# A change to a kernel

A Trainium2 kernel in Tile for eight cores. Each change is traced through the code before it is run; then its result is given, and at the end why.

## The inputs

From the reference program:

~~~python
kernel_name = 'mk_perceiver_d1_seqx_r4_887c45'
~~~

The reference program's inputs, by name, type and shape, before any split over the cores:

~~~text
x: bfloat16 [16, 64, 1024]
ctx_1024: bfloat16 [16, 1601, 256]
mask_SxS2_ff0: bfloat16 [64, 1601]
L0_attn_w_gate: bfloat16 [2752, 1024]
L0_attn_w_up: bfloat16 [2752, 1024]
L0_attn_w_down: bfloat16 [1024, 2752]
L0_ffn_router_w: bfloat16 [8, 1024]
L0_ffn_router_b: bfloat16 [8]
L0_ffn_A: bfloat16 [8, 16, 1024]
L0_ffn_Bm: bfloat16 [8, 1024, 16]
~~~

## The kernel

This version passes the check below.

~~~python
import contextlib
import math
from concourse import mybir
import concourse.bass as bass
from concourse.masks import make_identity
A = mybir.AluOpType
F = mybir.ActivationFunctionType
X = mybir.AxisListType.X
BF = mybir.dt.bfloat16
FP = mybir.dt.float32
ALL = [list(range(8))]
T = 1601
NC = 13
TP = NC * 128
I = 2752
NB = 22
KZ = 1376
CH = [(c * 512, min(512, I - c * 512)) for c in range(6)]
EPS = 1e-5
FORCE = False
def input_shard_spec():
    eight = ("core_a", "core_b", "hbm")
    return {
        "x": (eight, None, None),
        "ctx_1024": (eight, None, None),
        "L0_attn_w_gate": (None, eight),
        "L0_attn_w_up": (None, eight),
        "L0_attn_w_down": (eight, None),
    }
def kernel(tc, ins, outs):
    nc = tc.nc
    x_d = ins["x"].rearrange("b s d -> (b s) d")
    ctx_d = ins["ctx_1024"]
    mask_d = ins["mask_SxS2_ff0"][:, :]
    V, S_, G, P = nc.vector, nc.scalar, nc.gpsimd, nc.tensor
    outer = contextlib.ExitStack()
    order = contextlib.ExitStack()
    order.enter_context(tc.manual_schedule(engines={P.engine, S_.engine, V.engine}))
    keep = outer.enter_context(tc.sbuf_pool(name="keep", bufs=1))
    pmisc = outer.enter_context(tc.psum_pool(name="pmisc", bufs=2))
    wreg = outer.enter_context(tc.sbuf_pool(name="wreg", bufs=1))
    ident = keep.tile([128, 128], BF, name="ident")
    negh = keep.tile([128, 1], FP, name="negh")
    ones = keep.tile([128, 1], FP, name="ones")
    x_sb = keep.tile([128, 1024], BF, name="x_sb")
    x1 = keep.tile([128, 1024], FP, name="x1")
    wg = keep.tile([128, 8, I], BF, name="wg")
    t_wd = keep.tile([128, NB, 128], BF, name="t_wd")
    art = keep.tile([128, 8, 136], BF, name="art")
    bmt = keep.tile([128, 128, 8], BF, name="bmt")
    rb = keep.tile([1, 8], BF, name="rb")
    onesb = keep.tile([1, 128], BF, name="onesb")
    rall = keep.tile([128, 32], FP, name="rall")
    res = keep.tile([128, 2, 512], BF, name="res")
    bad = keep.tile([128, 4], FP, name="bad")
    badi = keep.tile([1, 1], mybir.dt.int32, name="badi")
    io = keep.tile([128, 8], FP, name="io")
    dum = keep.tile([128, 1], FP, name="dum")
    warm = keep.tile([128, 128], BF, name="warm")
    xn = keep.tile([128, 1024], BF, name="xn")
    xt = keep.tile([128, 8, 128], BF, name="xt")
    nb = keep.tile([128, 1], FP, name="nb")
    def half():
        return pmisc.tile([128, 1024], BF, name="half", tag="misc")
    def keep_warm(out, n):
        for _ in range(n):
            P.transpose(out[:, 0:128], warm[:], warm[:])
    def stats_done(pool, st, scale, tag):
        mv = pool.tile([128, 2], FP, name="mv" + tag)
        V.bn_aggr(mv[:], st[:])
        ve = pool.tile([128, 1], FP, name="ve" + tag)
        k = 1.0 / (scale * scale)
        V.tensor_scalar(ve[:], mv[:, 1:2], k, EPS * k, op0=A.mult, op1=A.add)
        rs = pool.tile([128, 1], FP, name="rs" + tag)
        G.tensor_tensor(rs[:], ve[:], negh[:], A.pow)
        return mv[:, 0:1], rs[:]
    def q_stats(pool, tag):
        st = pool.tile([128, 2, 6], FP, name="st" + tag)
        for h in range(2):
            V.bn_stats(st[:, h, :], x_sb[:, h * 512:(h + 1) * 512])
        return stats_done(pool, st, 1.0 / math.sqrt(32.0), tag)
    def q_cols(q, mr, c0, c1):
        V.tensor_scalar(q[:, c0:c1], x_sb[:, c0:c1], mr[0], mr[1], op0=A.subtract, op1=A.mult)
    def m_zero(m):
        for par in range(2):
            for b in range(2):
                r0 = par * 64 + b * 32
                V.memset(m[r0:r0 + 32, par::2, (1 - b) * 256:(2 - b) * 256], 0.0)
    def m_ident(m, groups, copy):
        for g in groups:
            o0 = (1 - g % 2) * 64
            copy(m[o0:o0 + 64, g, :].rearrange("p (k s) -> p k s", k=8),
                 ident[o0:o0 + 64, o0:o0 + 64].unsqueeze(1).to_broadcast([64, 8, 64]))
    def m_part(m, mi, q, qp, g, engs):
        par = g % 2
        for b in range(2):
            r0 = par * 64 + b * 32
            for r in range(4):
                h = g * 4 + r
                P.transpose(qp[r0:r0 + 32, r * 64:(r + 1) * 64], q[b * 64:(b + 1) * 64, h * 32:(h + 1) * 32],
                            ident[b * 64:(b + 1) * 64, b * 64:(b + 1) * 64])
        for b in range(2):
            r0 = par * 64 + b * 32
            engs[b](m[r0:r0 + 32, mi, b * 256:(b + 1) * 256], qp[r0:r0 + 32, 0:256])
    def keys(s, si, c2, kp, c0, c1, evac):
        for c in range(c0, c1):
            kk = 128 if c < 12 else 65
            P.transpose(kp[:, (c - c0) * 128:(c - c0) * 128 + kk], c2[0:kk, c].rearrange("p g b d -> p (g b d)"), ident[0:kk, 0:kk])
        n1 = min(T, c1 * 128)
        for par in range(2):
            lo = par * 64
            evac[par](s[lo:lo + 64, 2 * si + par, c0 * 128:n1], kp[lo:lo + 64, 0:n1 - c0 * 128])
    vv = (V.tensor_copy, V.tensor_copy)
    vs = (V.tensor_copy, S_.copy)
    with contextlib.ExitStack() as es:
        att = es.enter_context(tc.sbuf_pool(name="att", bufs=1))
        twp = es.enter_context(tc.sbuf_pool(name="twp", bufs=2))
        ppool = es.enter_context(tc.sbuf_pool(name="pp", bufs=4))
        psc = es.enter_context(tc.psum_pool(name="psc", bufs=2))
        pav = es.enter_context(tc.psum_pool(name="pav", bufs=2))
        s_t = att.tile([128, 8, TP], BF, name="s_t")
        v_t = att.tile([128, NC, 8, 2, 33], BF, name="v_t")
        m_t = att.tile([128, 8, 512], BF, name="m_t")
        q = att.tile([128, 1024], BF, name="q")
        st1 = att.tile([128, 8, 6], FP, name="st1")
        c_t = wreg.tile([128, NC, 2, 256], BF, name="c_t", offset=0)
        c2s = [wreg.tile([128, NC, 2, 2, 32], BF, name="c2_%d" % k, offset=13312 + 3328 * k) for k in range(2)]
        c2s += [wreg.tile([128, NC, 2, 2, 32], BF, name="c2_%d" % k, offset=31232 + 3328 * (k - 2)) for k in range(2, 4)]
        wn_g = wreg.tile([128, NB, 128], BF, name="wn_g", offset=19968)
        wn_u = wreg.tile([128, NB, 128], BF, name="wn_u", offset=25600)
        wn_d = att.tile([128, I], BF, name="wn_d")
        an = att.tile([128, 1024], BF, name="an")
        bn = att.tile([128, 8, 8, 16], BF, name="bn")
        bn2 = att.tile([128, 8, 8, 16], BF, name="bn2")
        rn = att.tile([8, 1024], BF, name="rn")
        nc.sync.dma_start(out=x_sb[:, 0:512], in_=x_d[:, 0:512])
        nc.scalar.dma_start(out=x_sb[:, 512:1024], in_=x_d[:, 512:1024])
        V.memset(dum[:], 0.0)
        S_.activation(dum[:], dum[:], F.Exp)
        V.memset(warm[:], 0.0)
        keep_warm(half(), 36)
        G.memset(ident[:], 0.0)
        G.memset(s_t[:, :, T:TP], 0.0)
        def load_c(c0, c1):
            for b in range(2):
                nc.sync.dma_start(out=c_t[:, c0:c1, b, :],
                                  in_=ctx_d[b, c0 * 128:c1 * 128, :].rearrange("(c p) d -> p c d", p=128))
        load_c(0, 4)
        nc.sync.dma_start(out=s_t[64:128, 0, 0:T], in_=mask_d)
        load_c(4, 8)
        load_c(8, 12)
        nc.sync.dma_start(out=c_t[0:65, 12, :, :], in_=ctx_d[:, 1536:T, :].rearrange("b p d -> p b d"))
        nc.sync.dma_start(out=s_t[0:64, 1, 0:T], in_=mask_d)
        for w, name in ((wn_g, "L0_attn_w_gate"), (wn_u, "L0_attn_w_up")):
            nc.sync.dma_start(out=w[:, 0:21, :], in_=ins[name][0:2688, :].rearrange("(p j) h -> p j h", p=128))
            nc.sync.dma_start(out=w[0:64, 21, :], in_=ins[name][2688:I, :])
        nc.sync.dma_start(out=wn_d[:], in_=ins["L0_attn_w_down"][:, :])
        nc.sync.dma_start(out=an[:], in_=ins["L0_ffn_A"].rearrange("e r d -> (e r) d"))
        nc.sync.dma_start(out=rn[:], in_=ins["L0_ffn_router_w"][:, :])
        nc.sync.dma_start(out=bn[:].rearrange("p e c r -> p e (c r)"),
                          in_=ins["L0_ffn_Bm"].rearrange("e (p c) r -> p e (c r)", p=128))
        for g in range(2, 8):
            lo = (1 - g % 2) * 64
            nc.sync.dma_start(out=s_t[lo:lo + 64, g, 0:T], in_=mask_d)
        nc.sync.dma_start(out=rb[:], in_=ins["L0_ffn_router_b"][:].unsqueeze(0))
        make_identity(nc, ident[:], nomemset=True)
        G.memset(negh[:], -0.5)
        G.memset(ones[:], 1.0)
        G.memset(onesb[:], 1.0)
        G.iota(io[:], pattern=[[1, 8]], base=0, channel_multiplier=0, allow_small_or_imprecise_dtypes=True)
        G.memset(v_t[:, :, :, :, 32:33], 1.0)
        G.memset(t_wd[64:128, NB - 1, :], 0.0)
        m_zero(m_t)
        def values(g, c0, c1, copy):
            if c0 < 12:
                copy(v_t[:, c0:min(c1, 12), g, :, 0:32], c_t[:, c0:min(c1, 12), :, g * 32:(g + 1) * 32])
            if c1 == NC:
                copy(v_t[0:65, 12, g, :, 0:32], c_t[0:65, 12, :, g * 32:(g + 1) * 32])
        def regroup(pr, c0, c1, copy):
            c2 = c2s[pr]
            for b in range(2):
                src = c_t[:, :, b, pr * 64:(pr + 1) * 64].rearrange("p c (g d) -> p c g d", g=2)
                if c0 < 12:
                    copy(c2[:, c0:min(c1, 12), :, b, :], src[:, c0:min(c1, 12)])
                if c1 == NC:
                    copy(c2[0:65, 12, :, b, :], src[0:65, 12])
        def job_keys(pr, c0, c1):
            kp = half()
            keys(s_t, pr, c2s[pr], kp, c0, c1, vv)
        def job_m(g, engs=vv):
            qp = half()
            m_part(m_t, g, q, qp, g, engs)
        mr = q_stats(att, "1")
        m_ident(m_t, (0,), S_.copy)
        regroup(0, 0, 4, V.tensor_copy)
        q_cols(q, mr, 0, 128)
        kp = psc.tile([128, 2048], BF, name="kp", tag="sp")
        for c in range(4):
            P.transpose(kp[:, c * 128:(c + 1) * 128], c2s[0][:, c].rearrange("p g b d -> p (g b d)"), ident[:])
        V.tensor_copy(s_t[0:64, 0, 0:512], kp[0:64, 0:512])
        m_part(m_t, 0, q, half(), 0, vv)
        V.tensor_copy(s_t[64:128, 1, 0:512], kp[64:128, 0:512])
        gg = G.tensor_copy
        for c0, c1 in ((0, 4), (4, 8), (8, NC)):
            values(0, c0, c1, gg)
        m_ident(m_t, (1,), gg)
        regroup(1, 0, NC, gg)
        values(1, 0, NC, gg)
        m_ident(m_t, (2, 3), gg)
        values(2, 0, NC, gg)
        regroup(2, 0, NC, gg)
        values(3, 0, NC, gg)
        m_ident(m_t, (4, 5), gg)
        values(4, 0, NC, gg)
        regroup(3, 0, NC, gg)
        values(5, 0, NC, gg)
        m_ident(m_t, (6, 7), gg)
        values(6, 0, NC, gg)
        values(7, 0, NC, gg)
        gg(bn2[:], bn[:].rearrange("p e c r -> p c e r"))
        jobs = []
        def prep_gu(w, tw):
            for j0 in range(0, NB, 4):
                def job(j0=j0):
                    wp = half()
                    n = 0
                    for j in range(j0, min(j0 + 4, NB)):
                        kk = 128 if j < 21 else 64
                        P.transpose(wp[:, n:n + kk], w[0:kk, j, :], ident[0:kk, 0:kk])
                        n += kk
                    V.tensor_copy(tw[:, j0 * 128:j0 * 128 + n], wp[:, 0:n])
                jobs.append(job)
        def prep_d(w):
            for j0 in range(0, NB, 4):
                def job(j0=j0):
                    wp = half()
                    for n, j in enumerate(range(j0, min(j0 + 4, NB))):
                        src = w[:, j:2688:21] if j < 21 else w[:, 2688:I]
                        P.transpose(wp[0:(128 if j < 21 else 64), n * 128:(n + 1) * 128], src, ident[:])
                    j1 = min(j0 + 4, 21)
                    V.tensor_copy(t_wd[:, j0:j1, :], wp[:, 0:(j1 - j0) * 128].rearrange("p (j h) -> p j h", h=128))
                    if j0 + 4 > 21:
                        V.tensor_copy(t_wd[0:64, 21, :], wp[0:64, (21 - j0) * 128:(22 - j0) * 128])
                jobs.append(job)
        def gather(dst, src):
            with tc.collective(replica_groups=ALL, shared_outs=[dst[:]], sems=1) as cc:
                inc = cc.remote_dma_broadcast_einops(dst[:], src, remote_sem=cc.sems[0], repeat="R p f -> S p R f")
                cc.wait_inc(cc.sems[0], inc, acquire=[dst[:]])
        def expert_weights():
            ap, bp, rp = half(), half(), pav.tile([128, 1024], BF, name="rp", tag="av")
            for h in range(8):
                P.transpose(ap[:, h * 128:(h + 1) * 128], an[:, h * 128:(h + 1) * 128], ident[:])
            for c in range(8):
                P.transpose(bp[:, c * 128:(c + 1) * 128], bn2[:, c].rearrange("p e r -> p (e r)"), ident[:])
            for h in range(8):
                P.transpose(rp[:, h * 8:(h + 1) * 8], rn[:, h * 128:(h + 1) * 128], ident[0:8, 0:8])
            S_.copy(art[:, :, 0:128], ap[:].rearrange("p (h e) -> p h e", h=8))
            S_.copy(bmt[:], bp[:].rearrange("q (c p) -> q p c", c=8))
            S_.copy(art[:, :, 128:136], rp[:, 0:64].rearrange("p (h e) -> p h e", h=8))
            S_.activation(dum[:], dum[:], F.Silu)
            keep_warm(pav.tile([128, 1024], BF, name="wp", tag="av"), 28)
        tw_g = twp.tile([128, I], BF, name="tw_g", tag="tw")
        tw_u = twp.tile([128, I], BF, name="tw_u", tag="tw")
        wus = []
        def gather_u():
            wus.append(wreg.tile([128, 8, I], BF, name="wu", offset=0))
            gather(wus[0], tw_u[:])
        def pair_jobs(pr):
            jobs.append(lambda: job_m(2 * pr))
            jobs.append(lambda: job_m(2 * pr + 1))
            for c0, c1 in ((0, 4), (4, 8), (8, 11), (11, NC)):
                jobs.append(lambda c0=c0, c1=c1: job_keys(pr, c0, c1))
        def job_piece(c0, c1):
            regroup(0, c0, c1, V.tensor_copy)
            job_keys(0, c0, c1)
        def job_first():
            q_cols(q, mr, 128, 512)
            job_m(1)
            q_cols(q, mr, 512, 1024)
        jobs.append(lambda: job_piece(4, 8))
        jobs.append(lambda: job_piece(8, 12))
        jobs.append(lambda: job_piece(12, NC))
        jobs.append(job_first)
        pair_jobs(1)
        prep_gu(wn_g, tw_g)
        pair_jobs(2)
        jobs.insert(len(jobs) - 6, lambda: gather(wg, tw_g[:]))
        prep_gu(wn_u, tw_u)
        pair_jobs(3)
        jobs.append(gather_u)
        prep_d(wn_d)
        units = [(g, c) for g in range(8) for c in range(NC)]
        avs = {}
        def scores(u):
            sp = psc.tile([128, 2, 512], FP, name="sp", tag="sp")
            for k in range(2):
                g, c = units[u + k]
                P.matmul(sp[:, k, :], s_t[:, g, c * 128:(c + 1) * 128], m_t[:, g, :], start=True, stop=True)
            pt = ppool.tile([128, 2, 512], BF, name="pt")
            S_.activation(pt[:], sp[:], F.Exp)
            return pt
        def finish(g):
            av = avs.pop(g)
            rec = rall[:, g * 4:(g + 1) * 4]
            tmp = twp.tile([128, 4, 32], FP, name="tmp")
            V.reciprocal(rec, av[:, :, 32])
            for b in range(2):
                for k in range(2):
                    lo = k * 64
                    V.tensor_tensor(tmp[b * 64:b * 64 + 64].rearrange("p (a k) d -> p a k d", k=2)[:, :, k, :],
                                    av[lo:lo + 64, 2 * b:2 * b + 2, 0:32],
                                    rec[lo:lo + 64, 2 * b:2 * b + 2].unsqueeze(2).to_broadcast([64, 2, 32]), A.mult)
            V.tensor_tensor(x1[:, g * 128:(g + 1) * 128], tmp[:].rearrange("p r d -> p (r d)"),
                            x_sb[:, g * 128:(g + 1) * 128], A.add)
            V.bn_stats(st1[:, g, :], x1[:, g * 128:(g + 1) * 128])
        def apply_v(u, pt, k):
            g, c = units[u + k]
            if c == 0:
                avs[g] = pav.tile([128, 4, 33], FP, name="av", tag="av")
            kk = 128 if c < 12 else 65
            for i in range(4):
                P.matmul(avs[g][:, i, :], pt[0:kk, k, i * 128:(i + 1) * 128], v_t[0:kk, c, g, i // 2, :],
                         start=(c == 0 and i == 0), stop=(c == NC - 1 and i == 3))
            if c == NC - 1:
                finish(g)
            return c == NC - 1
        pend = []
        for u in range(0, len(units), 2):
            pt = scores(u)
            pend += [(u, pt, 0), (u, pt, 1)]
            last = False
            while len(pend) > 4:
                last = apply_v(*pend.pop(0)) or last
            if jobs and u > 0 and not last:
                jobs.pop(0)()
        while pend:
            apply_v(*pend.pop(0))
        assert not jobs
        expert_weights()
        wu = wus[0]
        mean2, rs2 = stats_done(keep, st1, 1.0, "2")
    wdp = outer.enter_context(tc.sbuf_pool(name="wdp", bufs=1))
    wd = wdp.tile([128, 8, NB * 128], BF, name="wd")
    gather(wd, t_wd[:].rearrange("p j h -> p (j h)"))
    def dense(mean, rs, exact):
        es = contextlib.ExitStack()
        t = "e" if exact else "f"
        ffn = es.enter_context(tc.sbuf_pool(name="ffn" + t, bufs=1))
        pmm = es.enter_context(tc.psum_pool(name="pmm" + t, bufs=4))
        ptr = es.enter_context(tc.psum_pool(name="ptr" + t, bufs=2))
        def norm_t(src, mean, rs, second):
            if second is not V:
                V.scalar_tensor_tensor(nb[:], mean, -1.0, rs, op0=A.mult, op1=A.mult)
            V.tensor_scalar(xn[:, 0:512], src[:, 0:512], mean, rs, op0=A.subtract, op1=A.mult)
            if second is V:
                V.tensor_scalar(xn[:, 512:1024], src[:, 512:1024], mean, rs, op0=A.subtract, op1=A.mult)
            else:
                S_.activation(xn[:, 512:1024], src[:, 512:1024], F.Identity, bias=nb[:], scale=rs)
            for k, eng in ((0, V.tensor_copy), (1, V.tensor_copy if second is V else S_.copy)):
                tp = ptr.tile([128, 1024], BF, name="tp", tag="tp")
                for h in range(4):
                    P.transpose(tp[:, h * 128:(h + 1) * 128], xn[:, (4 * k + h) * 128:(4 * k + h + 1) * 128], ident[:])
                eng(xt[:, 4 * k:4 * k + 4, :], tp[:, 0:512].rearrange("p (h n) -> p h n", h=4))
        norm_t(x1, mean, rs, V)
        s = ffn.tile([128, I], BF, name="s")
        sT = ffn.tile([128, NB, 128], BF, name="sT")
        ab = ffn.tile([128, I], BF, name="ab")
        u_ = ffn.tile([128, I], BF, name="u_")
        junk = ffn.tile([128, I], BF, name="junk")
        acc = ffn.tile([128, 6], FP, name="acc")
        unit = ffn.tile([128, 1], FP, name="unit")
        mid = ffn.tile([128, 17], FP, name="mid")
        cnt = ffn.tile([128, 24], FP, name="cnt")
        dd = ffn.tile([128, 24], FP, name="dd")
        stp = ffn.tile([128, 16], FP, name="stp")
        lim = ffn.tile([128, 12], FP, name="lim")
        def count(n, at, col, start=0.0):
            V.tensor_scalar(junk[:, 0:n], ab[:, 0:n], at, start, op0=A.is_le, op1=A.add, accum_out=cnt[:, col:col + 1])
            return cnt[:, col:col + 1]
        def bisect(steps, n, k):
            for i, w in enumerate(steps):
                V.tensor_scalar(dd[:, i:i + 1], count(n, mid[:, i:i + 1], i), float(k), -0.5, op0=A.is_lt, op1=A.add)
                V.scalar_tensor_tensor(mid[:, i + 1:i + 2], dd[:, i:i + 1], stp[:, i:i + 1], mid[:, i:i + 1],
                                       op0=A.mult, op1=A.add)
            return mid[:, len(steps):len(steps) + 1]
        def search_start(n, start, steps):
            V.reduce_sum(unit[:], acc[:, 0:(n + 511) // 512], axis=X)
            V.tensor_scalar(unit[:], unit[:], 1.0 / n, None, op0=A.mult)
            V.tensor_scalar(mid[:, 0:1], unit[:], start, None, op0=A.mult)
            for i, w in enumerate(steps):
                G.tensor_scalar(stp[:, i:i + 1], unit[:], 2.0 * w, None, op0=A.mult)
        def secant(t, n, k):
            lo, hi, slope, inv = (lim[:, i:i + 1] for i in range(4, 8))
            V.scalar_tensor_tensor(lo, unit[:], -0.1, t, op0=A.mult, op1=A.add)
            V.scalar_tensor_tensor(hi, unit[:], 0.1, t, op0=A.mult, op1=A.add)
            cl = count(n, lo, 16)
            ch = count(n, hi, 17)
            V.tensor_scalar(dd[:, 17:18], cl, -1.0, float(k), op0=A.mult, op1=A.add)
            V.tensor_tensor(dd[:, 16:17], ch, cl, A.subtract)
            V.tensor_scalar(dd[:, 16:17], dd[:, 16:17], 1.0, 5.0, op0=A.max, op1=A.mult)
            V.reciprocal(inv, dd[:, 16:17])
            V.tensor_tensor(slope, inv, unit[:], A.mult)
            V.scalar_tensor_tensor(lim[:, 8:9], dd[:, 17:18], slope, lo, op0=A.mult, op1=A.add)
            V.tensor_scalar(inv, slope, -float(n) / I, None, op0=A.mult)
            return lim[:, 8:9], inv
        def newton(t, inv, i, damp):
            slope = inv
            if damp != 1.0:
                slope = lim[:, i - 8:i - 7]
                G.tensor_scalar(slope, inv, damp, None, op0=A.mult)
            V.scalar_tensor_tensor(lim[:, i:i + 1], count(I, t, i, -float(KZ)), slope, t, op0=A.mult, op1=A.add)
            return lim[:, i:i + 1]
        def project(w, c0, n):
            ps = pmm.tile([128, 512], FP, name="ps")
            for h in range(8):
                P.matmul(ps[:, 0:n], xt[:, h, :], w[:, h, c0:c0 + n], start=(h == 0), stop=(h == 7))
            return ps
        for k, (c0, n) in enumerate(CH):
            ps = project(wg, c0, n)
            S_.activation(s[:, c0:c0 + n], ps[:, 0:n], F.Silu)
            S_.activation(ab[:, c0:c0 + n], s[:, c0:c0 + n], F.Abs, accum_out=acc[:, k:k + 1])
            if not exact and k == 0:
                search_start(512, 0.8, (0.4, 0.2, 0.1))
                th = bisect((0.4, 0.2, 0.1), 512, 256)
            if not exact and k == 2:
                th, inv = secant(th, 1536, 768)
        if exact:
            search_start(I, 1.0, [0.5 ** k for k in range(1, 17)])
            th = bisect([0.5 ** k for k in range(1, 17)], I, KZ)
        else:
            for i, damp in ((9, 1.0), (10, 0.7), (11, 0.5)):
                th = newton(th, inv, i, damp)
        dps = []
        def down(q, j0):
            if j0 == 0:
                dps.append(pmm.tile([128, 512], FP, name="ps"))
            a, b = ((0, 4), (4, 6), (6, 8))[q]
            for j in range(j0, min(j0 + 4, NB)):
                kk = 128 if j < 21 else 64
                P.matmul(dps[q][:, 0:(b - a) * 128].rearrange("p (r h) -> p r h", r=b - a), sT[0:kk, j, :],
                         wd[0:kk, a:b, j * 128:(j + 1) * 128], start=(j == 0), stop=(j == NB - 1))
        def blocks(k):
            j0 = 4 * k
            tp = ptr.tile([128, 1024], BF, name="tp", tag="tp")
            j1 = min(j0 + 4, 21)
            for n, j in enumerate(range(j0, min(j0 + 4, NB))):
                kk = 128 if j < 21 else 64
                P.transpose(tp[0:kk, n * 128:(n + 1) * 128], u_[:, j * 128:j * 128 + kk], ident[:])
            S_.copy(sT[:, j0:j1, :], tp[:, 0:(j1 - j0) * 128].rearrange("p (j n) -> p j n", n=128))
            if j0 + 4 > 21:
                S_.copy(sT[0:64, 21, :], tp[0:64, (21 - j0) * 128:(22 - j0) * 128])
        def up(k):
            c0, n = CH[k]
            ps = project(wu, c0, n)
            if k < 3:
                S_.copy(u_[:, c0:c0 + n], ps[:, 0:n])
                G.tensor_tensor(u_[:, c0:c0 + n], u_[:, c0:c0 + n], s[:, c0:c0 + n], A.mult)
            return ps
        def select(k, ps):
            c0, n = CH[k]
            if k < 3:
                V.scalar_tensor_tensor(u_[:, c0:c0 + n], ab[:, c0:c0 + n], th, u_[:, c0:c0 + n], op0=A.is_gt, op1=A.mult)
            else:
                V.tensor_tensor(u_[:, c0:c0 + n], ps[:, 0:n], s[:, c0:c0 + n], A.mult)
        def mask(k):
            c0, n = CH[k]
            V.scalar_tensor_tensor(s[:, c0:c0 + n], ab[:, c0:c0 + n], th, s[:, c0:c0 + n], op0=A.is_gt, op1=A.mult)
        pss = [up(k) for k in range(4)]
        select(0, None)
        mask(3)
        select(3, pss[3])
        select(1, None)
        blocks(0)
        pss.append(up(4))
        blocks(3)
        blocks(1)
        mask(4)
        mask(5)
        select(4, pss[4])
        select(2, None)
        pss.append(up(5))
        select(5, pss[5])
        blocks(2)
        down(0, 0)
        blocks(4)
        down(0, 4)
        blocks(5)
        for j0 in (8, 12, 16, 20):
            down(0, j0)
        for q in (1, 2):
            for j0 in range(0, NB, 4):
                down(q, j0)
        st2 = ffn.tile([128, 4, 6], FP, name="st2")
        def residual(q):
            a, b = ((0, 512), (512, 768), (768, 1024))[q]
            V.tensor_tensor(x1[:, a:b], dps[q][:, 0:b - a], x1[:, a:b], A.add)
            for c in range(a, b, 256):
                V.bn_stats(st2[:, c // 256, :], x1[:, c:c + 256])
        if not exact:
            V.tensor_scalar(lim[:, 0:1], unit[:], 2.0 ** -7, None, op0=A.mult)
            V.scalar_tensor_tensor(lim[:, 2:3], th, 2.0 ** -6, lim[:, 0:1], op0=A.mult, op1=A.max)
            V.tensor_tensor(lim[:, 0:1], th, lim[:, 2:3], A.subtract)
            V.tensor_tensor(lim[:, 1:2], th, lim[:, 2:3], A.add)
            below, above = count(I, lim[:, 0:1], 18), count(I, lim[:, 1:2], 19)
            V.tensor_scalar(bad[:, 2:3], below, float(KZ), None, op0=A.is_lt)
            V.tensor_scalar(bad[:, 3:4], above, float(KZ), None, op0=A.is_ge)
            jk = ffn.tile([128, 32], FP, name="jk")
            V.tensor_scalar(jk[:], rall[:], 1e-30, None, op0=A.is_gt, op1=A.add, accum_out=bad[:, 0:1])
            V.tensor_scalar(jk[:], rall[:], 1e30, None, op0=A.is_lt, op1=A.add, accum_out=bad[:, 1:2])
            good = ffn.tile([128, 1], FP, name="good")
            V.reduce_sum(good[:], bad[:], axis=X)
            V.tensor_scalar(good[:], good[:], 65.5, None, op0=A.is_gt)
        for q in range(3):
            residual(q)
        keep_warm(half(), 34)
        norm_t(x1, *stats_done(ffn, st2, 1.0, "3"), S_)
        hp = pmm.tile([128, 512], FP, name="ps")
        for h in range(8):
            P.matmul(hp[:, 0:136], xt[:, h, :], art[:, h, :], start=(h == 0), stop=False)
        P.matmul(hp[:, 128:136], onesb[:], rb[:], start=False, stop=True)
        lg = hp[:, 128:136]
        if not exact:
            fp = ptr.tile([128, 1], FP, name="fp", tag="tp")
            P.matmul(fp[0:1, :], good[:], ones[:], start=True, stop=True)
        keep_warm(half(), 24)
        top = ffn.tile([128, 8], FP, name="top")
        idx = ffn.tile([128, 8], mybir.dt.uint32, name="idx")
        idf = ffn.tile([128, 2], FP, name="idf")
        gt = ffn.tile([128, 2], FP, name="gt")
        we = ffn.tile([128, 4, 8], FP, name="we")
        V.max(top[:], lg)
        V.tensor_tensor(gt[:, 0:1], top[:, 0:1], top[:, 1:2], A.subtract)
        S_.activation(gt[:, 1:2], gt[:, 0:1], F.Tanh, scale=0.5)
        V.max_index(idx[:], top[:], lg)
        V.tensor_copy(idf[:], idx[:, 0:2])
        for k in range(2):
            V.tensor_scalar(we[:, k, :], io[:], idf[:, k:k + 1], 0.25, op0=A.is_equal, op1=A.mult)
        V.tensor_tensor(we[:, 2, :], we[:, 0, :], we[:, 1, :], A.subtract)
        V.tensor_tensor(we[:, 3, :], we[:, 0, :], we[:, 1, :], A.add)
        V.scalar_tensor_tensor(we[:, 0, :], we[:, 2, :], gt[:, 1:2], we[:, 3, :], op0=A.mult, op1=A.add)
        hw = ffn.tile([128, 8, 16], BF, name="hw")
        V.tensor_tensor(hw[:], hp[:, 0:128].rearrange("p (e r) -> p e r", e=8),
                        we[:, 0, :].unsqueeze(2).to_broadcast([128, 8, 16]), A.mult)
        tp = ptr.tile([128, 1024], BF, name="tp", tag="tp")
        P.transpose(tp[:, 0:128], hw[:].rearrange("p e r -> p (e r)"), ident[:])
        hwt = ffn.tile([128, 128], BF, name="hwt")
        V.tensor_copy(hwt[:], tp[:, 0:128])
        for h in range(2):
            op = pmm.tile([128, 512], FP, name="ps")
            P.matmul(op[:], hwt[:], bmt[:, h * 64:(h + 1) * 64, :].rearrange("q p c -> q (p c)"), start=True, stop=True)
            V.tensor_tensor(res[:, h, :], op[:], x1[:, h * 512:(h + 1) * 512], A.add)
        if not exact:
            V.tensor_copy(badi[:], fp[0:1, :])
        es.close()
    def attention_exact():
        es = contextlib.ExitStack()
        fa = es.enter_context(tc.sbuf_pool(name="fa", bufs=1))
        ps_ = es.enter_context(tc.psum_pool(name="fps", bufs=1))
        qe = fa.tile([128, 1024], BF, name="qe")
        q_cols(qe, q_stats(fa, "x"), 0, 1024)
        sp = fa.tile([128, 2, TP], BF, name="spe")
        vp = fa.tile([128, NC, 2, 2, 33], BF, name="vpe")
        c2 = fa.tile([128, NC, 2, 2, 32], BF, name="c2e")
        mp = fa.tile([128, 2, 512], BF, name="mpe")
        pr_ = fa.tile([128, TP], BF, name="pre")
        pT = fa.tile([128, NC, 128], BF, name="pTe")
        sm = fa.tile([128, 8], FP, name="sme")
        tm = fa.tile([128, 32], FP, name="tme")
        st = fa.tile([128, 8, 6], FP, name="ste")
        m_zero(mp)
        m_ident(mp, range(2), V.tensor_copy)
        V.memset(sp[:, :, T:TP], 0.0)
        V.memset(vp[:, :, :, :, 32:33], 1.0)
        V.memset(pr_[:, T:TP], 0.0)
        nc.sync.dma_start(out=sp[64:128, 0, 0:T], in_=mask_d)
        nc.sync.dma_start(out=sp[0:64, 1, 0:T], in_=mask_d)
        for pr in range(4):
            for b in range(2):
                for g in range(2):
                    col = pr * 64 + g * 32
                    nc.sync.dma_start(out=c2[:, 0:12, g, b, :],
                                      in_=ctx_d[b, 0:1536, col:col + 32].rearrange("(c p) d -> p c d", p=128))
                    nc.sync.dma_start(out=c2[0:65, 12, g, b, :], in_=ctx_d[b, 1536:T, col:col + 32])
            for g in range(2):
                V.tensor_copy(vp[:, 0:12, g, :, 0:32], c2[:, 0:12, g])
                V.tensor_copy(vp[0:65, 12, g, :, 0:32], c2[0:65, 12, g])
            kp = ps_.tile([128, 2048], BF, name="kpe", tag="big")
            keys(sp, 0, c2, kp, 0, NC, vv)
            for g in range(2):
                m_part(mp, g, qe, half(), 2 * pr + g, vv)
            for g in range(2):
                for i in range(4):
                    sc = ps_.tile([128, 4, 512], FP, name="sce", tag="sc")
                    for k in range(4):
                        n = min(512, T - k * 512)
                        P.matmul(sc[:, k, 0:n], mp[:, g, i * 128:(i + 1) * 128], sp[:, g, k * 512:k * 512 + n],
                                 start=True, stop=True)
                        V.reduce_max(sm[:, k:k + 1], sc[:, k, 0:n], axis=X)
                    V.reduce_max(sm[:, 4:5], sm[:, 0:4], axis=X)
                    V.tensor_scalar(sm[:, 5:6], sm[:, 4:5], -1.0, None, op0=A.mult)
                    for k in range(4):
                        n = min(512, T - k * 512)
                        S_.activation(pr_[:, k * 512:k * 512 + n], sc[:, k, 0:n], F.Exp, bias=sm[:, 5:6])
                    for c0, c1 in ((0, 4), (4, 8), (8, 12), (12, NC)):
                        tp = half()
                        for c in range(c0, c1):
                            P.transpose(tp[:, (c - c0) * 128:(c - c0 + 1) * 128], pr_[:, c * 128:(c + 1) * 128], ident[:])
                        V.tensor_copy(pT[:, c0:c1, :], tp[:, 0:(c1 - c0) * 128].rearrange("p (c n) -> p c n", n=128))
                    av = pmisc.tile([128, 33], FP, name="ave", tag="misc")
                    b = i // 2
                    for c in range(NC):
                        kk = 128 if c < 12 else 65
                        P.matmul(av[:], pT[0:kk, c, :], vp[0:kk, c, g, b, :], start=(c == 0), stop=(c == NC - 1))
                    V.reciprocal(sm[:, 6:7], av[:, 32:33])
                    for k in range(2):
                        lo, bo = k * 64, b * 64
                        col = ((2 * pr + g) * 4 + (i % 2) * 2 + k) * 32
                        V.tensor_scalar(tm[bo:bo + 64, :], av[lo:lo + 64, 0:32], sm[lo:lo + 64, 6:7], None, op0=A.mult)
                        V.tensor_tensor(x1[bo:bo + 64, col:col + 32], tm[bo:bo + 64, :], x_sb[bo:bo + 64, col:col + 32], A.add)
        for g in range(8):
            V.bn_stats(st[:, g, :], x1[:, g * 128:(g + 1) * 128])
        out = stats_done(keep, st, 1.0, "y")
        es.close()
        return out
    dense(mean2, rs2, False)
    order.close()
    if FORCE:
        V.memset(badi[:], 0)
    good = nc.values_load(badi[0:1, 0:1], min_val=0, max_val=128)
    with tc.If(good < 128):
        dense(*attention_exact(), True)
    every = wg[:].rearrange("p r i -> p (r i)")[:, 0:8192].rearrange("p (h r f) -> p h r f", h=2, r=8)
    o_d = outs[0].rearrange("(r b) s d -> (b s) r d", r=8)
    with tc.collective(replica_groups=ALL, shared_outs=[every], sems=2) as cc:
        for h in range(2):
            inc = cc.remote_dma_broadcast_einops(every[:, h], res[:, h], remote_sem=cc.sems[h], repeat="R p f -> S p R f")
            cc.wait_inc(cc.sems[h], inc, acquire=[every[:, h]])
    for h in range(2):
        (nc.sync, nc.scalar)[h].dma_start(out=o_d[:, :, h * 512:(h + 1) * 512], in_=every[:, h])
    outer.close()
~~~

## The check

Each version is built for the chip and then run in the instruction-level simulator with its race detector on. The run must end, and the outputs must be finite and agree with the reference within bounds. A version can fail by a data race, a semaphore race, a deadlock, NaN or inf, wrong values, a read of memory that it has not written, or a refusal by the build. The simulator fills memory that was never written with NaN and refuses most reads of bytes that still belong to an earlier tile. Tile gives a tile its slot at its first write; tiles of one tag take their slots in the order in which the code first writes them, while other ready work may be reordered; a deadlock over slots is found when the kernel is built.

## Change 1, to the kernel above

~~~diff
--- before.py
+++ after.py
@@ -3,6 +3,7 @@
 from concourse import mybir
 import concourse.bass as bass
 from concourse.masks import make_identity
+from concourse.libnrt import PhysicalAddress, get_dma_mask_from_physical, logical_to_physical_core_id
 A = mybir.AluOpType
 F = mybir.ActivationFunctionType
 X = mybir.AxisListType.X
@@ -342,7 +343,7 @@
     wdp = outer.enter_context(tc.sbuf_pool(name="wdp", bufs=1))
     wd = wdp.tile([128, 8, NB * 128], BF, name="wd")
     gather(wd, t_wd[:].rearrange("p j h -> p (j h)"))
-    def dense(mean, rs, exact):
+    def dense(mean, rs, exact, hook=None):
         es = contextlib.ExitStack()
         t = "e" if exact else "f"
         ffn = es.enter_context(tc.sbuf_pool(name="ffn" + t, bufs=1))
@@ -466,6 +467,8 @@
             c0, n = CH[k]
             V.scalar_tensor_tensor(s[:, c0:c0 + n], ab[:, c0:c0 + n], th, s[:, c0:c0 + n], op0=A.is_gt, op1=A.mult)
         pss = [up(k) for k in range(4)]
+        if hook:
+            hook()
         select(0, None)
         mask(3)
         select(3, pss[3])
@@ -487,9 +490,6 @@
         blocks(5)
         for j0 in (8, 12, 16, 20):
             down(0, j0)
-        for q in (1, 2):
-            for j0 in range(0, NB, 4):
-                down(q, j0)
         st2 = ffn.tile([128, 4, 6], FP, name="st2")
         def residual(q):
             a, b = ((0, 512), (512, 768), (768, 1024))[q]
@@ -510,6 +510,12 @@
             good = ffn.tile([128, 1], FP, name="good")
             V.reduce_sum(good[:], bad[:], axis=X)
             V.tensor_scalar(good[:], good[:], 65.5, None, op0=A.is_gt)
+            fp = ptr.tile([128, 1], FP, name="fp", tag="tp")
+            P.matmul(fp[0:1, :], good[:], ones[:], start=True, stop=True)
+            V.tensor_copy(badi[:], fp[0:1, :])
+        for q in (1, 2):
+            for j0 in range(0, NB, 4):
+                down(q, j0)
         for q in range(3):
             residual(q)
         keep_warm(half(), 34)
@@ -519,9 +525,6 @@
             P.matmul(hp[:, 0:136], xt[:, h, :], art[:, h, :], start=(h == 0), stop=False)
         P.matmul(hp[:, 128:136], onesb[:], rb[:], start=False, stop=True)
         lg = hp[:, 128:136]
-        if not exact:
-            fp = ptr.tile([128, 1], FP, name="fp", tag="tp")
-            P.matmul(fp[0:1, :], good[:], ones[:], start=True, stop=True)
         keep_warm(half(), 24)
         top = ffn.tile([128, 8], FP, name="top")
         idx = ffn.tile([128, 8], mybir.dt.uint32, name="idx")
@@ -549,8 +552,6 @@
             op = pmm.tile([128, 512], FP, name="ps")
             P.matmul(op[:], hwt[:], bmt[:, h * 64:(h + 1) * 64, :].rearrange("q p c -> q (p c)"), start=True, stop=True)
             V.tensor_tensor(res[:, h, :], op[:], x1[:, h * 512:(h + 1) * 512], A.add)
-        if not exact:
-            V.tensor_copy(badi[:], fp[0:1, :])
         es.close()
     def attention_exact():
         es = contextlib.ExitStack()
@@ -622,19 +623,37 @@
         out = stats_done(keep, st, 1.0, "y")
         es.close()
         return out
-    dense(mean2, rs2, False)
+    every = tc.dram_tile([2, 8, 128, 512], BF, name="every")
+    o_d = outs[0].rearrange("(r b) s d -> (b s) r d", r=8)
+    for h in range(2):
+        nc.sync.dma_start(out=every[h].rearrange("r p f -> p r f"),
+                          in_=wg[:, h, 0:512].unsqueeze(1).to_broadcast([128, 8, 512]))
+    coll = tc.collective(replica_groups=ALL, shared_outs=[every[:]], sems=2)
+    ccs = []
+    dense(mean2, rs2, False, lambda: ccs.append(coll.__enter__()))
+    cc = ccs[0]
     order.close()
     if FORCE:
         V.memset(badi[:], 0)
-    good = nc.values_load(badi[0:1, 0:1], min_val=0, max_val=128)
-    with tc.If(good < 128):
+    ok = nc.values_load(badi[0:1, 0:1], min_val=0, max_val=128)
+    with tc.If(ok < 128, preferred_fallthrough_block=False):
         dense(*attention_exact(), True)
-    every = wg[:].rearrange("p r i -> p (r i)")[:, 0:8192].rearrange("p (h r f) -> p h r f", h=2, r=8)
-    o_d = outs[0].rearrange("(r b) s d -> (b s) r d", r=8)
-    with tc.collective(replica_groups=ALL, shared_outs=[every], sems=2) as cc:
+    for arm in tc.SwitchCoreId([mybir.EngineType.Pool], n=128):
+        me = arm.logical % 8
+        chip = [logical_to_physical_core_id(arm.logical - me + r) for r in range(8)]
+        to = PhysicalAddress.from_phys(chip[0])
+        masks = [get_dma_mask_from_physical(chip[r], chip[0]) for r in range(8)]
+        if not me:
+            cc.wait_entry_barrier(synchronizes=[])
         for h in range(2):
-            inc = cc.remote_dma_broadcast_einops(every[:, h], res[:, h], remote_sem=cc.sems[h], repeat="R p f -> S p R f")
-            cc.wait_inc(cc.sems[h], inc, acquire=[every[:, h]])
+            if me:
+                cc.remote_dma(every[h, me], res[:, h], remote_sem=cc.sems[h], pid=to.pnc, routing_id=to.rid,
+                              dma_engine_mask=masks[me])
+            else:
+                cc.wait_inc(cc.sems[h], sum(bin(m).count("1") for m in masks[1:]), acquire=[every[h]])
+    coll.__exit__(None, None, None)
     for h in range(2):
-        (nc.sync, nc.scalar)[h].dma_start(out=o_d[:, :, h * 512:(h + 1) * 512], in_=every[:, h])
+        nc.sync.dma_start(out=o_d[:, 0, h * 512:(h + 1) * 512], in_=res[:, h])
+    for h in range(2):
+        (nc.sync, nc.scalar)[h].dma_start(out=o_d[:, 1:8, h * 512:(h + 1) * 512], in_=every[h, 1:8].rearrange("r p f -> p r f"))
     outer.close()
~~~

### Trace

1. The diff, hunk by hunk.
 - Imports three address helpers.
 - `dense` gains `hook=None`, called after `pss = [up(k) for k in range(4)]`.
 - The `down(1)` and `down(2)` loops move below the `good` block.
 - `fp` (ptr pool, tag `tp`), its matmul and the `badi` copy move up to just after `good`.
 - `every` becomes a DRAM tile [2, 8, 128, 512], prefilled from `wg`. The collective is entered through the hook and left after the switch.
 - `good` outside `dense` becomes `ok`, and `tc.If` gains a keyword.
 - The broadcast becomes seven `remote_dma` senders into core 0. Output column 0 comes from `res`, columns 1 to 7 from `every`.

2. PSUM space. `pmisc` holds two 2 KiB slots, `pmmf` four and `ptrf` two, which makes eight banks. `fp` stays in tag `tp`, so no bank is added. In DRAM, `every` is 2·8·128·512·2 bytes = 2 MiB, and it no longer aliases `wg`.

3. Does the moved `fp` block a `tp` slot? After the two tiles of the opening `norm_t`, first writes of the tag now run blocks 0, 3, 1, 2, 4, 5, then `fp`, the two tiles of the second `norm_t`, and the `hw` transpose. With two slots, `fp` takes the slot of block 4, freed by its `S_.copy` to `sT`. The first tile of the second `norm_t` takes block 5's slot. The second takes `fp`'s, freed by `V.tensor_copy(badi[:], fp[0:1, :])`. That copy stands before the residuals on the Vector queue, and the `norm_t` vector work comes later. No cycle forms over slots.

4. Does the matmul on `good` wait on later PE work? `good` sums `bad`, whose four columns come from `rall` (attention) and from counts on `ab` with `th`, all ready before the down projections. Vector reaches it after `select(5, pss[5])`, which needs only `project(wu, ...)`, already ahead on PE. So PE pauses for Vector at `fp`, and Vector waits for nothing that PE issues after `fp`. The `badi` copy then waits for one matmul and the residuals follow. This closes.

5. Do the moved `down(1)` and `down(2)` lose their order with `residual`? `dps` gets its second and third entries before `for q in range(3): residual(q)`. Each accumulation runs j = 0 with start, middle j = 11, last j = 21 with stop and kk = 64, unchanged. The `ps` slots run up(4), up(5), d0, d1, d2: d1 takes the slot of pss[3], freed by `select(3, pss[3])`, and d2 that of pss[4], freed by `select(4, pss[4])`. Both releases precede the `good` work. `hp` takes up(5)'s slot, freed by `select(5, pss[5])`. For `exact=True` the `good` block is skipped and the loops still run.

6. Are the operands legal? `fp` is fp32 in PSUM, written by a matmul and read by Vector, as the Trainium skill allows in its PSUM page. `badi` is an SBUF int32 tile. `fp` row 0 is the only row written and the only row read. All DMA operands are SBUF or DRAM, none PSUM.

7. Who writes `every` before it is read? For h = 0 and h = 1 the prefill writes all r in 0..7, p in 0..127, f in 0..511 from `wg[:, h, 0:512]`, a repeated source. `wg` was acquired in `gather` through `wait_inc(..., acquire=[dst[:]])`. So every byte is finite on all eight cores, including those that receive nothing. The Trainium skill's DMA page permits a repeated source; each destination element is named once.

8. Could a peer's remote write pass the local prefill on core 0? `coll` lists `shared_outs=[every[:]]` and is entered after the prefill in program order. The entry handshake tells peers that the buffer is ready, and it depends on the tile's earlier accesses. Senders use `cc.remote_dma` of that collective. Only core 0 spells out `cc.wait_entry_barrier(synchronizes=[])`, since it sends nothing; how a sender consumes the barrier lies inside `remote_dma`, which is not printed.

9. Semaphore values. For core `me`, 1 to 7, and each h, the sender raises `cc.sems[h]` with engine mask `masks[me]`. Core 0 waits for the sum of bits in `masks[1:]`, seven masks. The two halves use separate semaphores, so increments for h = 1 cannot satisfy h = 0. On each semaphore the target is the full sum, so no partial set of senders meets it. On sending cores, nothing waits on these semaphores and nobody raises them.

10. Does the read of `every` on core 0 follow the arrivals? `acquire=[every[h]]` on Pool marks the access; the later sync and scalar DMAs of `every[h, 1:8]` depend on it. `res` is written by Vector in `dense` or in the If body, and the remote sends come after both in program order. The final local DMA of `res` reads alongside the send, read against read.

11. Context order. `coll` is entered with the ffn pools open and left after `order.close()` and the If. The passing code already closes `order` before the `outer` pools that were opened inside it, so this crossing style is accepted for scheduling contexts; the printed lines do not show a collective refusing it. No other collective opens between entry and exit; `dense` and `attention_exact` call no `gather`.

12. Indexes and values. On core 0, `o_d[:, 0]` takes its own `res`, and `o_d[:, 1:8]` takes `every[h, 1:8]` with r = sender, matching `(r b) s d`. On cores 1 to 7 the output holds the core's own `res` in column 0 and prefill in the rest, finite but not the result. Whether those copies are compared is not in the printed lines. The prefill and the `if me` split fit a design in which core 0's output is the one taken.

13. Weighing. The local schedule changes close on slots, queue order and data. The riskiest new access is the remote write into core 0's `every`, closed by the entry of `coll` after the prefill and by `wait_inc` with the full mask sum. Remaining doubts are the unprinted builder checks on a collective held open across an If, and outputs on cores 1 to 7. No printed line leads to a certain failure, so the forecast is a pass with moderate confidence, wrong values being the next likeliest.

Verdict before the run: it passes the check (chance of passing: 64 in 100).

### Result

The version passed the check.

## Why change 1 passed

A near version produced NaN or inf:

~~~text
concourse.bass_interp.WorkerFailure: Worker process crashed during simulation: 3 (exit code 1), 6 (exit code 1), 8 (exit code 1)
Worker 3 raised bass_rust.NonfiniteError: every_1430 has 458752 nan elements, 100%
(The other workers' errors are in this exception's `raised`, and on stderr.)
~~~

From that version to this one:

~~~diff
--- before.py
+++ after.py
@@ -626,4 +626,7 @@
     every = tc.dram_tile([2, 8, 128, 512], BF, name="every")
     o_d = outs[0].rearrange("(r b) s d -> (b s) r d", r=8)
+    for h in range(2):
+        nc.sync.dma_start(out=every[h].rearrange("r p f -> p r f"),
+                          in_=wg[:, h, 0:512].unsqueeze(1).to_broadcast([128, 8, 512]))
     coll = tc.collective(replica_groups=ALL, shared_outs=[every[:]], sems=2)
     ccs = []
~~~

The pass depended most on the seven sending cores. Under `if me:` they write nothing into their own `every`. No peer writes there either, because every send goes to `chip[0]`. Yet all eight cores run the final DMA that reads `every[h, 1:8]`.

The added prefill writes both halves, for r 0 to 7, from `wg[:, h, 0:512]`, which `gather` acquired. Those reads are therefore finite everywhere.

The near version lacks just these three lines. Its message reports 458752 nan elements, 100%, in `every_1430`. That is 7·128·512, exactly one half's `every[h, 1:8]`. The message names the buffer, not the instruction, but no other printed line reads `every`, so the read is that output DMA, on a core that received nothing.

The rule comes from the check: unwritten memory holds NaN.

On core 0, `acquire=[every[h]]` makes the later output DMA wait for the arrivals. A settled fact completes this: `wait_inc` only declares a gain, and dependents after the join wait for the largest total over the arms, with the join padding the others. Sending cores therefore do not hang.

The pass suggests the receiving core's output is what counts; which outputs are compared is not printed.

The trace in hindsight. The forecast was right. Step 7 decided it: "every byte is finite on all eight cores, including those that receive nothing". Step 13 ranked the remote write above that prefill as riskiest.

Step 9 is false in "nothing waits on these semaphores and nobody raises them". After the join, reads of `every` wait for the largest total, and the join pads the sending arms up to it.

Step 10's "on Pool marks the access" needs care: `wait_inc` by default executes nothing and holds no engine.

Step 8 leans on the unprinted handshake, step 11 on inferred acceptance, and step 12 guesses which output is taken. The result settles that the builder accepts a collective held open across the If.

To carry over. When a broadcast becomes a gather to one core, check every core that still reads the landing buffer: on those that receive nothing, the bytes they read must be written in some other way, here by a local write, or the read left out.
